# A change to a kernel

A Trainium2 kernel in raw Bass. Each change is traced through the code before it is run; then its result is given, and at the end why.

## The inputs

From the reference program:

~~~python
kernel_name = 'mk_lm_tower_d4_tok_ids256_r4_7a4506'
~~~

The reference program's inputs, by name, type and shape:

~~~text
x: int32 [64, 256]
itok_BS_0_255: int32 [64, 256]
itok_BS_0_511: int32 [64, 256]
itok_BS_0_127: int32 [64, 256]
itok_BS_0_63: int32 [64, 256]
itok_BS_0_3: int32 [64, 256]
L0_tok_E_et: float32 [64, 16]
L0_tok_E_fc: float32 [64, 16]
L0_tok_E_sc: float32 [128, 16]
L0_tok_E_of: float32 [128, 16]
L0_tok_E_tt: float32 [64, 16]
L0_tok_E_rc: float32 [4, 16]
L0_tok_W: float32 [64, 96]
L0_tok_b: float32 [64]
L0_tok_gamma: float32 [64]
L0_tok_beta: float32 [64]
L0_attn_Wq: float32 [64, 64]
L0_attn_Wk: float32 [64, 64]
L0_ffn_gamma: float32 [64]
L0_ffn_beta: float32 [64]
L0_ffn_Wr: float32 [64, 8]
L0_ffn_br: float32 [8]
L0_ffn_W1: float32 [8, 64, 128]
L0_ffn_b1: float32 [8, 128]
L0_ffn_W2: float32 [8, 128, 64]
L0_ffn_b2: float32 [8, 64]
L1_attn_w_qkv: float32 [64, 192]
L1_attn_b_qkv: float32 [192]
L1_attn_w_proj: float32 [64, 64]
L1_attn_b_proj: float32 [64]
L1_ffn_Wr: float32 [64, 8]
L1_ffn_br: float32 [8]
L1_ffn_W1: float32 [8, 64, 128]
L1_ffn_b1: float32 [8, 128]
L1_ffn_W2: float32 [8, 128, 64]
L1_ffn_b2: float32 [8, 64]
L1_ffn_gamma: float32 [64]
L1_ffn_beta: float32 [64]
L2_attn_WQ: float32 [64, 512]
L2_attn_WK: float32 [64, 512]
L2_attn_WV: float32 [64, 512]
L2_attn_Wout: float32 [512, 64]
L2_attn_bout: float32 [64]
L2_ffn_W_gat: float32 [64, 16]
L2_ffn_att_src: float32 [4, 4]
L2_ffn_att_dst: float32 [4, 4]
L2_ffn_b_gat: float32 [16]
L2_ffn_ln_gamma: float32 [16]
L2_ffn_ln_beta: float32 [16]
L2_ffn_W1: float32 [4, 64, 128]
L2_ffn_b1: float32 [4, 128]
L2_ffn_W2: float32 [4, 128, 64]
L2_ffn_b2: float32 [4, 64]
L2_ffn_edge_index: int32 [2, 262144]
L3_attn_w_qkv: float32 [64, 192]
L3_attn_w_proj: float32 [64, 64]
L3_attn_b_proj: float32 [64]
L3_attn_slopes: float32 [8]
L3_ffn_gate_w: float32 [64, 16]
L3_ffn_gate_b: float32 [16]
L3_ffn_w1: float32 [16, 64, 128]
L3_ffn_w2: float32 [16, 64, 128]
L3_ffn_w3: float32 [16, 128, 64]
~~~

## The kernel

This version passes the check below. Parts that the changes do not touch are left out, as marked.

~~~python
from contextlib import ExitStack
import concourse.bass as bass
from concourse import mybir
# ... lines 4 to 10 stand in the diff
AX = mybir.AxisListType
ds = bass.ds
P = 128
D = 64
B, S = 64, 256
TOKENS = B * S
TILES = TOKENS // P
TPB = S // P
# ... lines 19 to 72 left out
def embed(nc, g, ids, tables, W, b):
# ... lines 74 to 77 left out
    NG = len(groups)
# ... lines 79 to 81 left out
    PER_CAST = TOKENS // CASTS
    SEL_DONE = 1 + 2 * NG + 3
    SMALL = 2 + len(tables)
    with Stage(nc, "embed") as st:
        ids32 = g.XT[0:6, :].bitcast(I32)
        idsb = g.X[0:6].rearrange("p t d -> p (t d)").bitcast(BF16)[:, 0:TOKENS]
# ... lines 88 to 96 left out
        parts = st.sb("parts", [P, NG, 3, D], BF16)
# ... lines 98 to 100 left out
        hot = st.sb("hot", [P, 2, NG, 512], BF16)
# ... lines 102 to 114 left out
        with nc.Block() as block:
# ... lines 116 to 124 left out
            def _(pool):
# ... lines 126 to 134 left out
                for n, grp in enumerate(groups):
                    for m in range(2):
                        half = sel[:, n, 64 * m:64 * m + 64]
                        k = grp[m] if len(grp) == 2 else grp[0]
                        then(nc.gpsimd.affine_select(out=half, in_=half, compare_op=ALU.is_equal, fill=0.0, base=-k,
# ... lines 140 to 145 left out
            def _(act):
                for k, t in enumerate(ids):
                    act.dma_start(ids32[k:k + 1, :], t.rearrange("b s -> (b s)").unsqueeze(0)).then_inc(ids_in, 16)
                for i in range(NI):
                    if i >= 2:
                        act.wait_ge(hot_full, 2 * (i - 1))
                    for k in range(2):
                        act.wait_ge(spread_full, 2 * i + k + 1)
                        nc.scalar.copy(spread[:, i % 2, 2 * k:2 * k + 2, :], spread_p[k][:]).then_inc(spread_moved, 1)
            @block.vector
            def _(v):
# ... lines 157 to 188 left out
                vec.tensor_copy(parts[:, :, 2, :], left[:]).then_inc(parts_ready, 1)
# ... lines 190 to 194 left out
                for i in range(NI):
# ... lines 196 to 199 left out
                    for k, s in enumerate((slice(0, WHOLE), slice(WHOLE, NG))):
                        v.wait_ge(spread_moved, 2 * i + k + 1)
                        vec.tensor_scalar(hot[:, i % 2, s, :], spread[:, i % 2, s, :], lane_in[:, k:k + 1], None,
                                          ALU.is_equal).then_inc(hot_full, 1)
# ... lines 204 to 246 left out
def layernorm(nc, g, name, src, gamma=None, beta=None, keep=None, transposed=False, add=None, packed=False, doubled=False, constant=False, edges=None, drained=None, room=None):
    HT = 16
    NI = TILES // (2 * HT)
    N2 = D // 2
    with Stage(nc, name) as st:
# ... lines 252 to 256 left out
        if transposed:
            pt = [st.ps(f"pt{k}", [P, HT // 2 * P]) for k in range(2)]
        params, own = st.sem("params"), st.sem("vec_own")
        var_ready, std_ready = st.sem("var_ready"), st.sem("std_ready")
        normed, turned, evacuated, kept = (st.sem(n) for n in ("normed", "turned", "evacuated", "kept"))
        copies = keep is not None and transposed
        doubled_in = st.sem("doubled_in")
        with nc.Block() as block:
            if doubled:
                @block.sync
                def _(sp):
                    for c in range(2 * NI):
                        sp.wait_ge(evacuated, 4 + 2 * (c + 1))
                        s = slice(c * HT * P, (c + 1) * HT * P)
                        sp.dma_start(g.XT[D:P, s], g.XT[0:D, s]).then_inc(doubled_in, 16)
# ... lines 272 to 282 left out
            def _(v):
# ... lines 284 to 310 left out
                with v.Fori(0, NI) as i:
                    for n, step in enumerate(steps):
                        last = n == len(steps) - 1
                        for k in range(2):
                            s = ds((i * 2 + k) * HT, HT)
                            if n == 0:
                                if transposed:
                                    v.wait_ge(turned, 2 * i + k + 1)
# ... lines 319 to 328 left out
            def _(act):
                act.wait_ge(var_ready, 1)
                nc.scalar.activation(std[:], var[:], ACT.Sqrt, bias=g.eps[:], scale=1.0 / D).then_inc(std_ready, 1)
                if transposed:
# ... lines 333 to 335 left out
                    with act.Fori(0, NI) as i:
                        for k in range(2):
                            if copies:
                                act.wait_ge(normed, 2 * i + k + 1)
                                nc.scalar.copy(keep[:, ds((i * 2 + k) * HT, HT), :], xn[:, k]).then_inc(kept, 1)
                            act.wait_ge(turned, 2 * i + k + 3)
                            if packed:
                                nc.scalar.copy(g.XT[:, ds((i * 2 + k) * (HT // 2) * P, HT // 2 * P)], pt[k][:]).then_inc(evacuated, 2)
                                continue
                            xt = g.XT[0:D, ds((i * 2 + k) * HT * P, HT * P)].rearrange("d (m two q) -> d m two q", two=2, q=P)
                            for odd in range(2):
                                nc.scalar.copy(xt[:, :, odd, :], pt[k][D * odd:D * odd + D, :].rearrange("d (m q) -> d m q", q=P)).then_inc(evacuated, 1)
            if transposed:
                @block.tensor
                def _(pe):
                    pe.sem_inc(turned, 2)
                    with pe.Fori(0, NI) as i:
                        for k in range(2):
# ... lines 354 to 358 left out
                            t.then_inc(turned, 1)
def turned_norm(nc, g, name, src, keep=None, doubled=False, constant=False, known=False, again=None):
    HT = 16
    N2 = D // 2
    BUFS = 4
# ... lines 364 to 372 left out
    with Stage(nc, name) as st:
# ... lines 374 to 379 left out
        pt = [st.ps(f"pt{k}", [P, HT // 2 * P]) for k in range(BUFS)]
        params, own, ones_made, pool_own = (st.sem(n) for n in ("params", "vec_own", "ones_made", "pool_own"))
        var_ready, std_ready, scaled = st.sem("var_ready"), st.sem("std_ready"), st.sem("scaled")
        normed_a, normed_v, normed_p, turned, out_a, out_v, doubled_in = (
            st.sem(n) for n in ("normed_a", "normed_v", "normed_p", "turned", "out_a", "out_v", "doubled_in"))
# ... lines 385 to 391 left out
        def room_free(eng, n, mine):
            at = mine.index(n)
            if keep is None and at >= 2:
                eng.wait_ge(turned, ORDER.index(mine[at - 2]) + 1)
        def scale_known(eng, n):
            eng.wait_ge(scaled, n * HT // QT + 1)
        def out(eng, n, op, done):
            eng.wait_ge(turned, ORDER.index(n) + 1)
# ... lines 400 to 407 left out
        with nc.Block() as block:
            @block.sync
            def _(sp):
# ... lines 411 to 414 left out
                if doubled:
                    for n in ORDER:
# ... lines 417 to 421 left out
                        sp.dma_start(g.XT[D:P, s], g.XT[0:D, s]).then_inc(doubled_in, 16)
                    sp.wait_ge(doubled_in, 16 * len(ORDER))
            @block.gpsimd
            def _(pool):
                if ones:
                    nc.gpsimd.memset(xn[:, :, :, 0:1], 1.0).then_inc(ones_made, 1)
                for at, n in enumerate(BY_POOL):
# ... lines 429 to 432 left out
                    nc.gpsimd.tensor_tensor(to, src[:, s, first:], bc(mean[:, s], 2, D - first), ALU.subtract).then_inc(pool_own, 1)
# ... lines 434 to 543 left out
            def _(pe):
                if ones:
                    pe.wait_ge(ones_made, 1)
                for at, n in enumerate(ORDER):
# ... lines 548 to 559 left out
                    t.then_inc(turned, 1)
def top2_steps(nc, v, link, st, L, G, E, hot, tmp):
# ... lines 562 to 578 left out
    def vector_part():
# ... lines 580 to 584 left out
        nc.vector.tensor_tensor(v2[:], v2[:], v1[:], ALU.subtract).then_inc(diff_ready, 1)
# ... lines 586 to 593 left out
def route(nc, g, name, Wr, br, E, ahead, probs=False):
    with Stage(nc, name) as st:
# ... lines 596 to 607 left out
        hot, tmp = g.X[:, :, 0:E], g.X[:, :, E:2 * E]
        gates = GateSplit(nc, g, st, E, tmp)
        with nc.Block() as block:
            parts = {}
# ... lines 612 to 628 left out
            def _(v):
# ... lines 630 to 637 left out
                if probs:
                    link(nc.vector.tensor_reduce(mx[:], L, AX.X, ALU.max))
                    nc.vector.tensor_tensor(L, L, bc(mx[:], 2, E), ALU.subtract).then_inc(shifted, 1)
# ... lines 641 to 662 left out
class GateSplit:
# ... lines 664 to 666 left out
        self.rest = scratch
        self.pt = [st.ps(f"gt{k}", [P, 8 * P], BF16) for k in range(2)]
        self.split, self.turned, self.moved, self.zeroed = (
            st.sem(n) for n in ("gates_split", "gates_turned", "gates_moved", "gates_zeroed"))
    def gpsimd(self):
        self.nc.gpsimd.memset(self.g.GT[:, TOKENS // 2:].bitcast(F32), 0.0).then_inc(self.zeroed, 1)
    def vector(self, eng, link, G):
# ... lines 674 to 680 left out
        v.tensor_copy(lo, self.rest).then_inc(self.split, 1)
    def tensor(self, pe):
        pe.wait_ge(self.split, 1)
        for c in range(TILES // 16):
# ... lines 685 to 689 left out
            t.then_inc(self.turned, 1)
    def scalar(self, act):
        for c in range(TILES // 16):
            act.wait_ge(self.turned, c + 1)
            self.nc.scalar.copy(self.g.GT[:, c * 8 * P:(c + 1) * 8 * P], self.pt[c % 2][:]).then_inc(self.moved, 1)
# ... lines 695 to 761 left out
def experts(nc, g, name, tables, target=None, hide=0, measure=False):
# ... lines 763 to 770 left out
    with Stage(nc, name) as st:
        if not gated:
            rest = st.sb("b2rest", [P, D])
# ... lines 774 to 786 left out
        with nc.Block() as block:
# ... lines 788 to 792 left out
            def _(pe):
# ... lines 794 to 797 left out
                def hidden(u, w, bank):
                    i, e = divmod(u, E)
                    for odd, half in enumerate(halves):
                        m = nc.tensor.matmul(bank[:, odd, :], w[half, e, :], g.XT[half, i * U:(i + 1) * U], start=True, stop=True)
# ... lines 802 to 856 left out
            def _(act):
                act.wait_ge(loaded, 16 * LOADS)
                def move_y(i):
# ... lines 860 to 862 left out
                    nc.scalar.copy(yT[:], yp[:]).then_inc(y_moved, 1)
# ... lines 864 to 876 left out
            def _(v):
                link = chain(v, own)
                v.wait_ge(loaded, 16 * LOADS)
                if not gated:
                    nc.vector.tensor_copy(b2s[0][:], b2f[:]).then_inc(b2_ready, 1)
                    v.wait_ge(b2_ready, 1)
                    link(nc.vector.tensor_tensor(rest[:], b2f[:], b2s[0][:], ALU.subtract))
                    nc.vector.tensor_copy(b2s[1][:], rest[:]).then_inc(b2_ready, 1)
                    v.wait_ge(b2_ready, 2)
                    link(nc.vector.tensor_tensor(rest[:], rest[:], b2s[1][:], ALU.subtract))
                    nc.vector.tensor_copy(b2s[2][:], rest[:]).then_inc(b2_ready, 1)
# ... lines 888 to 916 left out
                    link(moments(NB - 1))
def allocate(nc, ctx):
    g = Shared()
    def sb(name, shape, dt=F32):
# ... lines 921 to 930 stand in the diff
    g.eps, g.lane = sb("eps", [P, 1]), sb("lane", [P, 1])
    return g
def store(nc, g, out):
    with Stage(nc, "store") as st:
# ... lines 935 to 943 left out
def attn0(nc, g, I):
# ... lines 945 to 947 left out
    with Stage(nc, "attx") as kept:
# ... lines 949 to 951 left out
        with Stage(nc, "atta") as st:
# ... lines 953 to 961 left out
            pt, op = st.ps("pt", [P, TPB, S]), st.ps("op", [P, 512])
            names = ("loaded", "M_made", "M_ready", "ones_set", "t_full", "t_moved", "s_full", "reduced", "max_ready",
                     "prob_ready", "turned", "probT_ready", "o_full", "inverted", "o_added")
            (loaded, M_made, M_ready, ones_set, t_full, t_moved, s_full, reduced, max_ready,
             prob_ready, turned, probT_ready, o_full, inverted, o_added) = (st.sem(n) for n in names)
# ... lines 967 to 969 left out
            with nc.Block() as block:
# ... lines 971 to 981 left out
                def _(pe):
# ... lines 983 to 986 left out
                    def half_x(b, a):
                        return g.XT[halves[a], b * P:(b + 1) * P]
# ... lines 989 to 1004 left out
                    def turn(b):
# ... lines 1006 to 1008 left out
                        for j in range(TPB):
                            for q in range(TPB):
                                m = nc.tensor.transpose(pt[:, j, q * P:(q + 1) * P], prob[:, b % 2, q, j * P:(j + 1) * P], g.ident[:])
                        m.then_inc(turned, 1)
# ... lines 1013 to 1031 left out
                def _(act):
                    def exps(b):
                        act.wait_ge(max_ready, b + 1)
                        if b >= 2:
                            act.wait_ge(turned, b - 1)
# ... lines 1037 to 1040 left out
                    def move_turned(b):
                        act.wait_ge(turned, b + 1)
                        if b >= 2:
                            act.wait_ge(o_full, b - 1)
                        nc.scalar.copy(probT[:, b % 2], pt[:]).then_inc(probT_ready, 1)
                    def move_queries(b):
# ... lines 1047 to 1049 left out
                        nc.scalar.copy(tT[:, b % 2].rearrange("d (a j) -> d a j", a=TPB), t_p[:, :, 0:P]).then_inc(t_moved, 1)
# ... lines 1051 to 1085 left out
def attn2(nc, g, q, I):
    turned_norm(nc, g, "ln_ac", g.H, doubled=True)
    HEADS = 8
# ... lines 1089 to 1092 left out
    with Stage(nc, "attc") as st:
# ... lines 1094 to 1126 left out
        with nc.Block() as block:
# ... lines 1128 to 1151 left out
            def _(pe):
# ... lines 1153 to 1181 left out
                def values(b):
# ... lines 1183 to 1261 left out
            def _(act):
                nc.scalar.preload_act_table_set("natural_log_exp_and_others")
                for n, w in enumerate(("WQ", "WK", "WV")):
                    act.wait_ge(w_turned, n + 1)
                    nc.scalar.copy(wT[w].rearrange("d h c -> d (h c)"), tx[0:D, 0:HEADS * D]).then_inc(w_moved, 1)
# ... lines 1267 to 1303 left out
            def _(v):
# ... lines 1305 to 1313 left out
                vec.tensor_tensor(heads, heads, bc(lnv[0:D, 0].rearrange("p n h a -> p (n h a)")[:, 0:HEADS], 2, D),
                                  ALU.subtract).then_inc(ab_moved, 1)
# ... lines 1316 to 1334 left out
                def shift(b):
                    v.wait_ge(ln_ready, b + 1)
                    vec.scalar_tensor_tensor(r[:, b % 2], lnv[:, b % 2], -1.0 / scale, mx[:, b % 2], ALU.mult,
                                             ALU.subtract).then_inc(r_ready, 1)
# ... lines 1339 to 1375 left out
def attn1(nc, g, I):
    turned_norm(nc, g, "ln_attb", g.H, constant=True)
    HEADS, DH, NEIGHBOURS = 8, 8, 31
    SETS, GROUPS, ROWS = 2, 4, 32
# ... lines 1380 to 1384 left out
    lanes = [slice(ROWS * c, ROWS * c + ROWS) for c in range(GROUPS)]
    with Stage(nc, "attb") as st:
# ... lines 1387 to 1397 left out
        rows = st.sb("rows", [2 * HEADS, 2, P])
# ... lines 1399 to 1414 left out
        with nc.Block() as block:
            @block.sync
            def _(sp):
# ... lines 1418 to 1428 left out
                for b in range(B):
# ... lines 1430 to 1432 left out
                    for u in range(2):
                        for s in range(SETS):
                            at = (u * SETS + s) * GROUPS
                            sp.dma_start(q[DH:P:ROWS, b % NB, s, u, :], rows[at:at + GROUPS, b % 2, :]).then_inc(rows_in[b % 2], 16)
# ... lines 1437 to 1458 left out
            def _(pe):
# ... lines 1460 to 1471 left out
                def values(b):
# ... lines 1473 to 1540 left out
            def _(act):
# ... lines 1542 to 1553 left out
                def move_out(b):
# ... lines 1555 to 1557 left out
                    nc.scalar.copy(o[:, b % 2], o_p).then_inc(o_moved, 1)
# ... lines 1559 to 1566 left out
            def _(v):
# ... lines 1568 to 1594 left out
                def move_rows(b):
                    if b >= 2:
                        v.wait_ge(rows_in[b % 2], 64 * (b // 2))
                    vec.tensor_copy(rows[:, b % 2, :], rows_p).then_inc(rows_ready, 1)
# ... lines 1599 to 1623 left out
def attn3(nc, g, I):
    turned_norm(nc, g, "ln_attd", g.H, known=True)
    HEADS, DH = 8, 8
    SETS, GROUPS, ROWS = 2, 4, 32
    NB = 4
    halves = [slice(0, D), slice(D, P)]
    lanes = [slice(ROWS * c, ROWS * c + ROWS) for c in range(GROUPS)]
    with Stage(nc, "attd") as st:
# ... lines 1632 to 1660 left out
        with nc.Block() as block:
# ... lines 1662 to 1755 left out
            def _(act):
# ... lines 1757 to 1761 left out
                def move_out(b):
# ... lines 1763 to 1765 left out
                    nc.scalar.copy(oT[:, b % 2], o_p).then_inc(o_moved, 1)
# ... lines 1767 to 1849 left out
def route_sequences(nc, g, name, Wr, br, E, ahead):
    capacity = float(-(-TOKENS * 5 // (4 * E)))
    with Stage(nc, name) as st:
        w, bias = st.sb("w", [P, E]), st.sb("bias", [B, E])
        mean = st.sb("mean", [P, B])
        rw, load, hot, tmp, gt = (st.sb(n, [B, 1, E]) for n in ("rw", "load", "hot", "tmp", "gt"))
# ... lines 1856 to 1858 left out
        rest = st.sb("rest", [P, TILES, E])
# ... lines 1860 to 1865 left out
        with nc.Block() as block:
            parts = {}
# ... lines 1868 to 1884 left out
            def _(v):
                link = chain(v, own)
                def softmax(turn):
                    link(nc.vector.tensor_reduce(mx[:], rw[:], AX.XY, ALU.max))
                    nc.vector.tensor_scalar(rw[:], rw[:], mx[:], None, ALU.subtract).then_inc(shifted, 1)
# ... lines 1890 to 1939 left out
class EdgeOrder:
# ... lines 1941 to 1975 left out
        self.at = {"vector": 0, "sync": 0}
# ... lines 1977 to 1986 left out
    def load(self, sp, edges):
        rows = edges.rearrange("two (p f) -> two p f", p=P)
        sp.dma_start(self.bufs[0].bitcast(I32), rows[0]).then_inc(self.loaded, 16)
        sp.dma_start(self.other.bitcast(I32), rows[1]).then_inc(self.loaded, 16)
    def signs(self, v):
        vec = self.nc.vector
# ... lines 1993 to 2002 left out
        vec, n = self.nc.vector, self.at["vector"]
# ... lines 2004 to 2108 left out
HEADS2, CH = 4, 16
TAB = CH + HEADS2
ST = 2 * HEADS2 + CH
class Gat:
    def __init__(self, nc, g, ctx):
# ... lines 2114 to 2117 left out
        self.start_row, self.end_row = (sb(n, [P, TILES], I32) for n in ("start_row", "end_row"))
        self.first_row = sb("first_row", [P, 1], I32)
        self.first_end = sb("first_end", [P, 1], I32)
        self.t_table = nc.dram_tensor("gat_node_table", [TOKENS, TAB], F32).ap()
        self.t_dst = nc.dram_tensor("gat_dst_table", [TOKENS, HEADS2], F32).ap()
        self.t_starts = nc.dram_tensor("gat_starts", [EDGES + TOKENS, HEADS2], F32).ap()
        self.t_state = nc.dram_tensor("gat_states", [EDGES + 1, ST], F32).ap()
        self.t_carry = nc.dram_tensor("gat_carries", [P, ST], F32).ap()
        self.t_end = nc.dram_tensor("gat_end_rows", [TOKENS, 1], I32).ap()
        self.t_edge_dst = nc.dram_tensor("gat_row_ends", [2, P], I32).ap()
# ... lines 2128 to 2134 left out
def table_row(v, link, out, node, tmp):
    link(v.tensor_scalar(out, node, P - 1, 7, ALU.bitwise_and, ALU.logical_shift_left))
    link(v.tensor_scalar(tmp, node, 7, P - 1, ALU.logical_shift_right, ALU.bitwise_and))
    link(v.tensor_tensor(out, out, tmp, ALU.bitwise_or))
def lane_of_nodes(nc, g, q, order):
    with Stage(nc, "ends") as st:
        samples = st.sb("samples", [P, SAMPLES])
        last, low = st.sb("last", [P, 1], I32), st.sb("low", [P, 2], I32)
        parts = st.sb("parts", [P, 2])
        count, hot, tri = st.sb("count", [P, P]), st.sb("hot", [P, 2, P]), st.sb("tri", [P, P])
# ... lines 2145 to 2149 left out
        keys, dst, spare = order.sorted_keys(), order.other.bitcast(I32), order.spare()
        with nc.Block() as block:
# ... lines 2152 to 2167 left out
            def _(pe):
                pe.wait_ge(hot_ready, 2)
                nc.tensor.matmul(count_p[:], hot[:, 0, :], hot[:, 1, :], start=True, stop=True).then_inc(counted, 1)
# ... lines 2171 to 2175 left out
            def _(v):
                vec = nc.vector
                link = chain(v, own)
                link(vec.tensor_scalar(dst, keys.bitcast(I32), NODE_BITS, LOW, ALU.logical_shift_right, ALU.bitwise_and))
# ... lines 2180 to 2182 left out
                link(vec.tensor_scalar(low[:, 1:2], last[:], 7, None, ALU.logical_shift_right))
                link(vec.tensor_copy(parts[:], low[:]))
                v.wait_ge(made, 1)
                for n in range(2):
                    vec.tensor_scalar(hot[:, n, :], iota[:], parts[:, n:n + 1], None, ALU.is_equal).then_inc(hot_ready, 1)
# ... lines 2188 to 2196 left out
                link(vec.tensor_tensor(order.lane[:], order.lane[:], tot[:], ALU.subtract))
# ... lines 2198 to 2200 left out
def locate_runs(nc, g, q, order):
    with Stage(nc, "runs") as st:
        shift, wrap, later = st.sb("shift", [P, P]), st.sb("wrap", [P, P]), st.sb("later", [P, TILES])
        has, end, a, node = (st.sb(n, [P, TILES]) for n in ("has", "end", "a", "node"))
        ends, first_tmp = st.sb("ends", [P, 2], I32), st.sb("first_tmp", [P, 1], I32)
# ... lines 2206 to 2209 left out
        with nc.Block() as block:
            @block.sync
            def _(sp):
                sp.wait_ge(ends_ready, 1)
                with nc.allow_non_contiguous_dma(reason="two columns, turned"):
# ... lines 2215 to 2222 left out
            def _(v):
                vec = nc.vector
                link = chain(v, own)
                keys, dst = q.keys.bitcast(I32), q.dst.bitcast(I32)
# ... lines 2227 to 2232 left out
                link(vec.tensor_scalar(dst, keys, NODE_BITS, LOW, ALU.logical_shift_right, ALU.bitwise_and))
# ... lines 2234 to 2245 left out
                link(vec.tensor_tensor(a[:], start[:], node[:], ALU.subtract))
                link(vec.tensor_tensor(a[:], a[:], has[:], ALU.mult))
                link(vec.tensor_tensor(a[:], a[:], node[:], ALU.add))
                link(vec.tensor_copy(q.start_row[:], a[:]))
                table_row(vec, link, q.first_row[:], ends[:, 0:1], first_tmp[:])
                link(vec.tensor_tensor(q.keep[:, 1:], dst[:, 1:], dst[:, :-1], ALU.is_equal))
# ... lines 2252 to 2258 stand in the diff
BLOCKS = 4
LOW_PLACES = TILES // BLOCKS
LOW_BITS = LOW_PLACES.bit_length() - 1
HOT_COLUMNS = CHUNKS * ON_PE
class HotPlaces:
    def __init__(self, nc, g, q, st):
        self.nc, self.g = nc, g
        room = g.XT[:, TOKENS // 2:TOKENS // 2 + 3 * 1024].rearrange("p (k n) -> p k n", k=3)
        self.src = q.src_row.bitcast(I32).rearrange("p (n c) -> p n c", c=CHUNK)[:, :, BY_DMA:]
        self.whole, self.place = room[:, 0, 0:HOT_COLUMNS], room[:, 1, 0:HOT_COLUMNS]
        self.blocks = [(at, min(P, HOT_COLUMNS - at)) for at in range(0, HOT_COLUMNS, P)]
        self.turned = room[:, 2].bitcast(F16)[:, 0:len(self.blocks) * P]
        self.pt = st.ps("places", [P, 2 * 512])
        self.table = q.t_place
        self.split, self.placed, self.places_turned, self.places_moved, self.places_out = (
            st.sem(n) for n in ("split", "placed", "places_turned", "places_moved", "places_out"))
        self.OUT = 32
    def vector(self, v):
        vec = self.nc.vector
        whole = self.whole.bitcast(I32)
        vec.tensor_scalar(whole.rearrange("p (n c) -> p n c", c=ON_PE), self.src, LOW_BITS, None,
                          ALU.logical_shift_right).then_inc(self.split, 1)
        v.wait_ge(self.split, 1)
        vec.tensor_copy(self.place, whole).then_inc(self.placed, 1)
    def tensor(self, pe):
        pe.wait_ge(self.placed, 1)
        for n, (at, width) in enumerate(self.blocks):
            m = self.nc.tensor.transpose(self.pt[0:width, n * P:(n + 1) * P], self.place[:, at:at + width], self.g.ident[:])
        m.then_inc(self.places_turned, 1)
    def scalar(self, act):
# ... lines 2289 to 2295 stand in the diff
        sp.wait_ge(self.places_moved, 1)
        sp.dma_start(self.table[0:at, :].rearrange("(b c) e -> c b e", c=P),
                     self.turned[:, 0:full * P].rearrange("p (b e) -> p b e", e=P)).then_inc(self.places_out, 16)
        sp.dma_start(self.table[at:at + width, :], self.turned[0:width, full * P:]).then_inc(self.places_out, 16)
def node_logits(nc, g, q, W, att_src, att_dst):
    with Stage(nc, "nodes") as st:
        w = st.sb("w", [P, CH])
        att = st.sb("att", [P, 2, CH])
        prod = st.sb("prod", [P, TILES, CH])
        zeros = st.sb("zeros", [P, (EDGES + TOKENS) * HEADS2 // P // 4])
        first = st.sb("first", [P, HEADS2])
        lane_end = st.sb("lane_end", [P, 1], I32)
        neutral = st.sb("neutral", [1, ST])
        hp = st.ps("h", [P, 2, TILES // 2, CH])
# ... lines 2310 to 2314 left out
        with nc.Block() as block:
# ... lines 2316 to 2339 left out
            def _(pe):
                pe.wait_ge(loaded, 64)
                for t in range(TILES):
                    half, c = slice(D * (t % 2), D * (t % 2) + D), t // 2
                    m = nc.tensor.matmul(hp[:, t % 2, c, :], g.XT[half, c * P:(c + 1) * P], w[half, :], start=True, stop=True)
# ... lines 2345 to 2350 left out
            def _(v):
# ... lines 2352 to 2359 left out
                h = q.table[:, :, 0:CH]
                link(vec.tensor_copy(h.rearrange("p (m two) c -> p two m c", two=2), hp[:]))
                for n, logits in enumerate((q.table[:, :, CH:TAB], q.a_dst[:])):
# ... lines 2363 to 2387 left out
class RunningSoftmax:
    def __init__(self, st, parts, C, decay=None, reset=None):
        self.C = C
        self.diff = st.sb("diff", [parts, 2, C, HEADS2])
        self.reset = st.sb("reset", [parts, C]) if reset is None else reset
        self.decay = st.sb("decay", [parts, C, HEADS2]) if decay is None else decay
        self.addend = st.sb("addend", [parts, C, HEADS2 + CH])
    def maxima(self, v, link, out, before, e, keep):
# ... lines 2396 to 2400 left out
        v.tensor_tensor(self.diff[:, 0], e, out[:, :, 0:HEADS2], ALU.subtract)
        v.tensor_tensor(self.diff[:, 1, 0, :], before[:, 0:HEADS2], out[:, 0, 0:HEADS2], ALU.subtract)
        link(v.tensor_tensor(self.diff[:, 1, 1:], out[:, 0:C - 1, 0:HEADS2], out[:, 1:C, 0:HEADS2], ALU.subtract))
        return v.tensor_scalar(self.diff[:, 1], self.diff[:, 1], 0.0, None, ALU.min)
    def sums(self, v, link, out, before, keep, values, weights=None):
# ... lines 2406 to 2412 left out
        for h in range(HEADS2):
            m = v.tensor_tensor(self.addend[:, :, HEADS2 + 4 * h:HEADS2 + 4 * h + 4], values[:, :, 4 * h:4 * h + 4],
                                bc(w[:, :, h], 2, 4), ALU.mult)
        link(m)
        for c in range(HEADS2 + CH):
            h = c if c < HEADS2 else (c - HEADS2) // 4
            m = v.tensor_tensor_scan(out[:, :, HEADS2 + c], self.decay[:, :, h], self.addend[:, :, c],
                                     before[:, HEADS2 + c:HEADS2 + c + 1], ALU.mult, ALU.add)
        return m
def leaky(v, out, x):
    return v.scalar_tensor_tensor(out, x, 0.2, x, ALU.mult, ALU.max)
# ... lines 2424 to 2430 stand in the diff
    with Stage(nc, "edges") as st:
        starts = st.sb("starts", [P, 2, C, HEADS2])
        idx = st.sb("idx", [P, 2, C], I32)
        inp_m, acc_m, reset = (st.sb(n, [P, HEADS2, W]) for n in ("inp_m", "acc_m", "reset"))
        inp_s, acc_s = (st.sb(n, [P, HEADS2, 1 + PERH, W]) for n in ("inp_s", "acc_s"))
        diff = st.sb("diff", [P, 2, HEADS2, C])
        lanes = st.sb("lanes", [P, GROUPS, PER_GROUP, P], F16)
        att = st.sb("att", [P, CH])
        nodes_i, nodes = st.sb("nodes_i", [P, BLOCKS], I32), st.sb("nodes", [P, BLOCKS])
        pow2 = st.sb("pow2", [P, LOW_BITS], I32)
        own_p = st.ps("own_p", [P, 3 * 512])
        decay = own_p[:, 0:HEADS2 * (1 + PERH) * W].rearrange("p (h j t) -> p h j t", h=HEADS2, j=1 + PERH)
        keep, bits = st.sb("keep", [P, C]), st.sb("bits", [P, LOW_BITS, ON_PE], I32)
        state = g.GT[:].bitcast(F32)[:, 0:2 * C * ST].rearrange("p (k c r) -> p k c r", k=2, r=ST)
        hot = g.hot_room[:].rearrange("p (s b t e) -> p s b t e", s=2, b=BLOCKS, t=PER_GROUP)
# ... lines 2446 to 2452 stand in the diff
        a_dst = g.XT[:, at:at + 2 * HEADS2 * C].rearrange("p (k h t) -> p k h t", k=2, h=HEADS2)
        places = q.t_place.rearrange("c e -> (c e)")
        banks = [st.ps(f"bank{m}", [P, WIDE]) for m in range(BANKS)]
        (split, numbered, powers, att_in, hot_ready, bank_full, fetched_in, halved, selected, pe_passed, act_passed, dve_passed) = (
            st.sem(n) for n in ("split", "numbered", "powers", "att_in", "hot_ready", "bank_full", "fetched_in", "halved", "selected",
# ... lines 2458 to 2463 left out
        with nc.Block() as block:
            @block.sync
            def _(sp):
# ... lines 2467 to 2471 left out
                def columns(n, j):
                    if not (isinstance(n, int) and n == 0):
                        sp.wait_ge(hot_ready, (n - 1) * GROUPS + j + 1)
                    at = (n * ON_PE + j * PER_GROUP) * P
                    sp.dma_start(lanes[:, j].rearrange("p t e -> p (t e)"),
                                 places[ds(at, PER_GROUP * P)].partition_broadcast(P)).then_inc(lanes_in[j], 16)
# ... lines 2478 to 2501 left out
            def _(pool):
                nc.gpsimd.iota(nodes_i[:], pattern=[[1, BLOCKS]], base=0, channel_multiplier=BLOCKS).then_inc(numbered, 1)
                for s in range(LOW_BITS):
                    nc.gpsimd.memset(pow2[:, s:s + 1], LOW >> (s + 1)).then_inc(powers, 1)
                with pool.Fori(0, NI) as i:
                    for k in range(2):
                        pool.wait_ge(idx_ready, 2 * i + k + 1)
                        wait_apart(pool, rows_used, 2 * i + k + 1, passed)
                        for c in range(BY_DMA):
                            nc.gpsimd.indirect_dma_start(
                                out=rows[:, k, c, :], out_offset=None, in_=q.t_table,
                                in_offset=bass.IndirectOffsetOnAxis(ap=idx[:, k, c:c + 1], axis=0)).then_inc(gathered[k], 16)
            @block.tensor
            def _(pe):
                def fetch(n, j, k):
                    wait_apart(pe, hot_ready, n * GROUPS + j + 1, pe_passed)
                    for t in range(PER_GROUP):
# ... lines 2519 to 2529 stand in the diff
                            fetch(2 * i + k, j, k)
            @block.scalar
            def _(act):
                act.sem_inc(fetched_in, BANKS)
                act.sem_inc(state_ready, 1)
                def take(n, j, k):
# ... lines 2536 to 2542 stand in the diff
                    nc.scalar.activation(inp_s[:, :, 0, 1:], diff[:, 0], ACT.Exp).then_inc(exped, 1)
                    nc.scalar.activation(decay[:, :, :, 1:], bc(diff[:, 1], 2, 1 + PERH), ACT.Exp).then_inc(exped, 1)
                def states(c, k, i):
                    act.wait_ge(stored[k], 16 * i + 16)
                    act.wait_ge(sums_ready, c + 1)
                    by_time = state[:, k].rearrange("p c r -> p r c")
                    nc.scalar.copy(by_time[:, 0:HEADS2, :], acc_m[:, :, 1:])
                    nc.scalar.copy(by_time[:, HEADS2:2 * HEADS2, :], acc_s[:, :, 0, 1:])
                    nc.scalar.copy(by_time[:, 2 * HEADS2:, :].rearrange("p (h e) c -> p h e c", h=HEADS2),
# ... lines 2552 to 2569 left out
            def _(v):
                vec = nc.vector
                PER = 7
                src_row = q.src_row.bitcast(I32)
                def fetch(c, k):
                    return vec.tensor_copy(idx[:, k], src_row[:, ds(c * C, C)])
                def low_bits(c):
                    at = src_row[:, ds(c * C + BY_DMA, ON_PE)]
                    return vec.tensor_tensor(bits[:], bc(at, 1, LOW_BITS), bc(pow2[:], 2, ON_PE), ALU.bitwise_and)
# ... lines 2579 to 2585 stand in the diff
                        prepare(n, j + 2, k)
# ... lines 2587 to 2593 stand in the diff
                    for s in range(LOW_BITS - 1):
                        w = LOW >> (s + 1)
                        vec.copy_predicated(at[:, :, :, 0:w], taken(s, w), at[:, :, :, w:2 * w]).then_inc(halved, 1)
                        v.wait_ge(halved, s + 1)
                    vec.tensor_copy(to, at[:, :, :, 0]).then_inc(halved, 1)
                    v.wait_ge(halved, LOW_BITS)
                    v.sem_clear(halved)
                    vec.copy_predicated(to, bc(bits[:, LOW_BITS - 1, j * PER_GROUP:(j + 1) * PER_GROUP], 2, CH),
                                        at[:, :, :, 1]).then_inc(selected, 1)
                def maxima(c, k, i, more):
# ... lines 2604 to 2616 left out
                    values = rows[:, k, BY_DMA:, 0:CH]
                    prod = inp_s[:, :, 1:, 1:1 + ON_PE].rearrange("p h e t -> p t h e")
                    link(vec.tensor_tensor(prod, values.rearrange("p t (h e) -> p t h e", h=HEADS2),
                                           bc(att[:].rearrange("p (h e) -> p h e", h=HEADS2), 1, ON_PE), ALU.mult))
                    link(vec.reduce_sum(rows[:, k, BY_DMA:, CH:TAB], prod, AX.X))
# ... lines 2622 to 2627 left out
                    link(vec.tensor_tensor(e, rows[:, k, :, CH:TAB].rearrange("p t h -> p h t"), a_dst[:, k], ALU.add))
# ... lines 2629 to 2631 left out
                    vec.tensor_tensor(diff[:, 0], e, acc_m[:, :, 1:], ALU.subtract)
                    link(vec.tensor_tensor(diff[:, 1], acc_m[:, :, 0:C], acc_m[:, :, 1:], ALU.subtract))
                    vec.scalar_tensor_tensor(diff[:, 1], diff[:, 1], 0.0, reset[:, :, 1:], ALU.min, ALU.add).then_inc(diff_ready, 1)
                    assert link.count[0] == PER
                def sums(c, k):
                    vec.tensor_copy(inp_s[:, :, :, 0], acc_s[:, :, :, C])
                    v.wait_ge(exped, 2 * c + 2)
                    values = rows[:, k, :, 0:CH].rearrange("p t (h e) -> p h e t", h=HEADS2)
                    vec.tensor_tensor(inp_s[:, :, 1:, 1:], values, bc(inp_s[:, :, 0, 1:], 2, PERH), ALU.mult).then_inc(rows_used, 1)
# ... lines 2641 to 2649 left out
                v.sem_inc(rows_used, 2)
                v.sem_inc(selected, 2)
                for k in range(2):
                    fetch(k, k).then_inc(idx_ready, 1)
                v.wait_ge(powers, LOW_BITS)
# ... lines 2655 to 2675 stand in the diff
                for j in range(GROUPS):
                    select(0, j, 0)
                    ahead(0, j, 0)
                def step(c, k, i, more):
                    last = isinstance(c, int) and c == CHUNKS - 1
# ... lines 2681 to 2694 left out
def carry_states(nc, g, q):
    with Stage(nc, "carry") as st:
# ... lines 2697 to 2699 left out
        ends = st.sb("ends", [1, 2, P], I32)
        whole, cont = st.sb("whole", [1, P]), st.sb("cont", [1, P])
        mine, prior = st.sb("mine", [P, 1], I32), st.sb("prior", [P, 1], I32)
# ... lines 2703 to 2705 left out
        part = st.sb("part", [P, HEADS2 + CH])
# ... lines 2707 to 2711 left out
        with nc.Block() as block:
# ... lines 2713 to 2739 left out
            def _(v):
# ... lines 2741 to 2747 left out
                link(vec.tensor_tensor(whole[:], ends[:, 0, :], ends[:, 1, :], ALU.is_equal))
                link(vec.tensor_tensor(cont[:, 1:], ends[:, 0, 1:], ends[:, 1, :-1], ALU.is_equal))
                link(vec.tensor_tensor(cont[:], cont[:], whole[:], ALU.mult))
# ... lines 2751 to 2756 left out
                link(vec.tensor_tensor(joins[:], mine[:], prior[:], ALU.is_equal))
# ... lines 2758 to 2763 left out
                link(vec.tensor_tensor(weight[:, 0, :], carry[:, 0:HEADS2], merged[:, 0:HEADS2], ALU.subtract))
                vec.tensor_tensor(weight[:, 1, :], first[:, 0:HEADS2], merged[:, 0:HEADS2], ALU.subtract).then_inc(diff_ready, 1)
                v.wait_ge(weighed, 1)
                link(vec.tensor_scalar(weight[:, 0, :], weight[:, 0, :], joins[:], None, ALU.mult))
                for to, values, n in ((part[:], carry, 0), (merged[:, HEADS2:], first, 1)):
                    vec.tensor_tensor(to[:, 0:HEADS2], values[:, HEADS2:2 * HEADS2], weight[:, n, :], ALU.mult)
                    link(vec.tensor_tensor(to[:, HEADS2:].rearrange("p (h e) -> p h e", h=HEADS2),
                                           values[:, 2 * HEADS2:].rearrange("p (h e) -> p h e", h=HEADS2),
                                           bc(weight[:, n, :], 2, CH // HEADS2), ALU.mult))
                vec.tensor_tensor(merged[:, HEADS2:], merged[:, HEADS2:], part[:], ALU.add).then_inc(merged_ready, 1)
                v.wait_ge(merged_ready, 1)
def node_gates(nc, g, q, b_gat, gamma, beta, ahead):
    E = 4
    GROUPS = 4
    GT = TILES // GROUPS
    with Stage(nc, "gates") as st:
# ... lines 2780 to 2783 left out
        num = st.sb("num", [P, TILES, CH])
        part = flat[:, TILES * ST:TILES * (ST + CH)].rearrange("p (t c) -> p t c", c=CH)
        params = st.sb("params", [P, 3, CH])
        mean = st.sb("mean", [P, TILES])
        L, G = (st.sb(n, [P, TILES, E]) for n in ("L", "G"))
        hot, tmp = (g.XT[:, at:at + TILES * E].rearrange("p (t e) -> p t e", e=E) for at in (TOKENS // 2, TOKENS // 2 + TILES * E))
# ... lines 2790 to 2793 left out
        with nc.Block() as block:
            parts = {}
# ... lines 2796 to 2801 left out
            def _(v):
                vec = nc.vector
                link = chain(v, own)
                link(vec.tensor_tensor(own_e[:], q.table[:, :, CH:TAB], q.a_dst[:], ALU.add))
                link(leaky(vec, own_e[:], own_e[:]))
                v.wait_ge(loaded, 48)
                for n in range(GROUPS):
# ... lines 2809 to 2811 left out
                    vec.tensor_tensor(diff[:, n, 0], run[:, s, 0:HEADS2], m[:, s], ALU.subtract)
                    vec.tensor_tensor(diff[:, n, 1], own_e[:, s], m[:, s], ALU.subtract).then_inc(diff_ready, 1)
# ... lines 2814 to 2843 left out
            def _(act):
# ... lines 2845 to 2848 left out
                nc.scalar.activation(mean[:], mean[:], ACT.Sqrt, bias=g.eps[:], scale=1.0 / CH).then_inc(std_ready, 1)
# ... lines 2850 to 2930 left out
~~~

## The check

Each version is built for the chip and then run in the instruction-level simulator with its race detector on. The run must end, and the outputs must be finite and agree with the reference within bounds. A version can fail by a data race, a semaphore race, a deadlock, NaN or inf, wrong values, a read of memory that it has not written, or a refusal by the build. The simulator fills memory that was never written with NaN and refuses most reads of bytes that still belong to an earlier tile.

## Change 1, to the kernel above

~~~diff
--- before.py
+++ after.py
@@ -4,7 +4,6 @@
 F32 = mybir.dt.float32
 BF16 = mybir.dt.bfloat16
 F16 = mybir.dt.float16
-F32R = mybir.dt.float32r
 I32 = mybir.dt.int32
 ACT = mybir.ActivationFunctionType
 ALU = mybir.AluOpType
@@ -921,10 +920,10 @@
         return ctx.enter_context(nc.sbuf_tensor(name, shape, dt))
     g.H = sb("H", [P, TILES, D])
     g.X = sb("X", [P, TILES, D])
-    g.part_room = nc.alloc_sbuf_tensor_at("part_room", [P, TOKENS // 4], F32R, offset=nc.sbuf_base - TOKENS * D * 4 // P)
+    g.part_room = nc.alloc_sbuf_tensor_at("part_room", [P, 3 * TOKENS // 8], BF16, offset=nc.sbuf_base - TOKENS * D * 4 // P)
     g.XT = sb("XT", [P, TOKENS])
     g.GT = sb("GT", [P, TOKENS], BF16)
-    g.hot_room = nc.alloc_sbuf_tensor_at("hot_room", [P, 5 * 1024], F32R, offset=nc.sbuf_base - 2 * TOKENS + 12 * 1024)
+    g.hot_room = nc.alloc_sbuf_tensor_at("hot_room", [P, 5 * 1024], BF16, offset=nc.sbuf_base - 2 * TOKENS + 12 * 1024)
     g.ident, g.ones = sb("ident", [P, P]), sb("ones", [P, P])
     g.identb = sb("identb", [P, P], BF16)
     g.stats = sb("stats", [P, TILES, 6])
@@ -2252,7 +2251,7 @@
                 link(vec.memset(q.keep[:, 0:1], 0.0))
                 table_row(vec, link, q.src_row.bitcast(I32), keys, dst)
 CHUNK = 64
-GROUPS, PER_GROUP = 5, 5
+GROUPS, PER_GROUP = 4, 5
 ON_PE = GROUPS * PER_GROUP
 BY_DMA = CHUNK - ON_PE
 CHUNKS = ROW // CHUNK
@@ -2289,7 +2288,8 @@
         act.wait_ge(self.places_turned, 1)
         full, (_, width) = len(self.blocks) - 1, self.blocks[-1]
         for a, b, rows in ((0, 512, P), (512, full * P, P), (full * P, (full + 1) * P, width)):
-            m = self.nc.scalar.copy(self.turned[0:rows, a:b], self.pt[0:rows, a:b])
+            if b > a:
+                m = self.nc.scalar.copy(self.turned[0:rows, a:b], self.pt[0:rows, a:b])
         m.then_inc(self.places_moved, 1)
     def sync(self, sp):
         full, (at, width) = len(self.blocks) - 1, self.blocks[-1]
@@ -2424,7 +2424,7 @@
 def edge_softmax(nc, g, q, att_src):
     C, W = CHUNK, CHUNK + 1
     NI = CHUNKS // 2
-    PARTS, BANKS = 2, 5
+    PARTS, BANKS = 3, 5
     LOW = LOW_PLACES
     WIDE = LOW * CH
     PERH = CH // HEADS2
@@ -2446,7 +2446,7 @@
         parts = g.part_room[:].rearrange("p (s b c u) -> p s b c u", s=PARTS, b=BLOCKS, c=CH)
         fetched = g.XT[:, TOKENS // 2:TOKENS // 2 + 2 * PER_GROUP * WIDE].rearrange(
             "p (s t c u) -> p s t c u", s=2, t=PER_GROUP, c=CH)
-        whole = g.XT[:, TOKENS // 2:TOKENS // 2 + TILES * CH].rearrange("p (b c u) -> p b c u", b=BLOCKS, c=CH)
+        rest = g.XT[:, TOKENS // 2:TOKENS // 2 + TILES * CH].rearrange("p (b c u) -> p b c u", b=BLOCKS, c=CH)
         at = TOKENS // 2 + 2 * PER_GROUP * WIDE
         rows = g.XT[:, at:at + 2 * C * TAB].rearrange("p (k c r) -> p k c r", k=2, r=TAB)
         at += 2 * C * TAB
@@ -2519,11 +2519,11 @@
                         pe.wait_ge(fetched_in, n * ON_PE + j * PER_GROUP + t + 1)
                         for b in range(BLOCKS):
                             for p in range(PARTS):
-                                m = nc.tensor.matmul(banks[t % BANKS][:], hot[:, (k + j) % 2, b, t, :],
+                                m = nc.tensor.matmul(banks[t % BANKS][:], hot[:, (k * GROUPS + j) % 2, b, t, :],
                                                      parts[:, p, b].rearrange("p c u -> p (c u)"),
                                                      start=b == 0 and p == 0, stop=b == BLOCKS - 1 and p == PARTS - 1)
                         m.then_inc(bank_full, 1)
-                pe.wait_ge(split, 3)
+                pe.wait_ge(split, 2 * PARTS - 1)
                 with pe.Fori(0, NI) as i:
                     for k in range(2):
                         for j in range(GROUPS):
@@ -2536,7 +2536,7 @@
                     wait_apart(act, selected, n * GROUPS + j + 1, act_passed)
                     for t in range(PER_GROUP):
                         act.wait_ge(bank_full, n * ON_PE + j * PER_GROUP + t + 1)
-                        nc.scalar.copy(fetched[:, (k + j) % 2, t].rearrange("p c u -> p (c u)"),
+                        nc.scalar.copy(fetched[:, (k * GROUPS + j) % 2, t].rearrange("p c u -> p (c u)"),
                                        banks[t % BANKS][:]).then_inc(fetched_in, 1)
                 def exps(c):
                     act.wait_ge(diff_ready, c + 1)
@@ -2579,7 +2579,7 @@
                 def prepare(n, j, k):
                     v.wait_ge(lanes_in[j], 16 * n + 16)
                     for b in range(BLOCKS):
-                        m = vec.tensor_scalar(hot[:, (k + j) % 2, b], lanes[:, j], nodes[:, b:b + 1], None, ALU.is_equal)
+                        m = vec.tensor_scalar(hot[:, (k * GROUPS + j) % 2, b], lanes[:, j], nodes[:, b:b + 1], None, ALU.is_equal)
                     m.then_inc(hot_ready, 1)
                 def ahead(n, j, k):
                     if j + 2 < GROUPS:
@@ -2587,7 +2587,7 @@
                     elif not (isinstance(n, int) and n == CHUNKS - 1):
                         prepare(n + 1, j + 2 - GROUPS, 1 - k)
                 def select(n, j, k):
-                    at = fetched[:, (k + j) % 2]
+                    at = fetched[:, (k * GROUPS + j) % 2]
                     to = rows[:, k, BY_DMA + j * PER_GROUP:BY_DMA + (j + 1) * PER_GROUP, 0:CH]
                     taken = lambda s, w: bc(bc(bits[:, s, j * PER_GROUP:(j + 1) * PER_GROUP], 2, CH), 3, w)
                     wait_apart(v, fetched_in, n * ON_PE + (j + 1) * PER_GROUP + BANKS, dve_passed)
@@ -2655,21 +2655,22 @@
                 low_bits(0).then_inc(cleared, 1)
                 values = q.table[:, :, 0:CH].rearrange("p (b u) c -> p b c u", b=BLOCKS)
                 for b in range(BLOCKS):
-                    m = vec.tensor_scalar(whole[:, b].bitcast(I32), values[:, b].bitcast(I32), 12, 12, ALU.logical_shift_right,
-                                          ALU.logical_shift_left)
+                    m = vec.tensor_copy(parts[:, 0, b], values[:, b])
                 m.then_inc(split, 1)
-                v.wait_ge(split, 1)
-                for b in range(BLOCKS):
-                    m = vec.tensor_copy(parts[:, 0, b], whole[:, b])
-                m.then_inc(split, 1)
-                for b in range(BLOCKS):
-                    m = vec.tensor_tensor(parts[:, 1, b], values[:, b], whole[:, b], ALU.subtract)
-                m.then_inc(split, 1)
+                for p in range(1, PARTS):
+                    v.wait_ge(split, 2 * p - 1)
+                    for b in range(BLOCKS):
+                        m = vec.tensor_tensor(rest[:, b], values[:, b] if p == 1 else rest[:, b], parts[:, p - 1, b], ALU.subtract)
+                    m.then_inc(split, 1)
+                    v.wait_ge(split, 2 * p)
+                    for b in range(BLOCKS):
+                        m = vec.tensor_copy(parts[:, p, b], rest[:, b])
+                    m.then_inc(split, 1)
                 v.wait_ge(numbered, 1)
                 vec.tensor_copy(nodes[:], nodes_i[:]).then_inc(numbered, 1)
                 v.wait_ge(numbered, 2)
                 v.wait_ge(cleared, 6)
-                v.wait_ge(split, 3)
+                v.wait_ge(split, 2 * PARTS - 1)
                 v.wait_ge(att_in, 16)
                 prepare(0, 0, 0)
                 prepare(0, 1, 0)
~~~

### Trace

1. Hunks in order.
- The `F32R` name goes.
- `part_room` becomes `[P, 3 * TOKENS // 8]` BF16 and `hot_room` becomes BF16 with the same 5120 columns. Both are aliases placed over X and GT.
- `GROUPS` goes from 5 to 4, so `ON_PE` is 20 and `BY_DMA` is 44.
- `HotPlaces.scalar` skips an empty slice.
- `PARTS` goes from 2 to 3.
- `whole` becomes `rest` in XT.
- The slot index becomes `(k * GROUPS + j) % 2` in `fetch`, `take`, `prepare` and `select`.
- The tensor queue's wait on `split` becomes `2 * PARTS - 1`.
- The vector split of the table is rewritten as three bf16 parts.

2. Removed name. Could some unprinted line still use `F32R`? The printed uses were the two allocations, and both changed. The omitted lines cannot be examined, and no printed line is left with the name.

3. Room for the aliases.
- `parts` needs 3 * 4 * 16 * 32 = 6144 elements, and 3 * 16384 / 8 = 6144. That is 12288 bytes, against 16384 before, from the start of the 32768-byte X.
- `hot` needs 2 * 4 * 5 * 128 = 5120 elements, or 10240 bytes. GT takes 32768 bytes, and `hot_room` starts 12288 bytes into it.
- `state` uses 2 * 64 * 24 = 3072 floats, exactly 12288 bytes, so it ends where `hot` begins. `hot` ends at 22528, inside GT.
Both footprints shrink without moving their start.

4. `HotPlaces` geometry. `CHUNKS` is defined from a `ROW` that is not printed. The passing version needed a non-empty slice (512, full * P), and its 25 * CHUNKS columns had to fit the 1024 of `pt`, so CHUNKS lies between 26 and 40. It is even because the loop goes by pairs.
- With 32 chunks, HOT_COLUMNS = 640: five blocks, all 128 wide, `full` = 4, `width` = 128.
- The scalar copies are (0, 512), then (512, 512), which is skipped, then (512, 640) with 128 rows.
- `m` is set by the last one, so `places_moved` is still incremented once.
- `sync` stores rows 0 to 511 from `turned[:, 0:512]` and rows 512 to 639 from `turned[0:128, 512:]`; two DMAs match `OUT` = 32.
Is a column of `turned` read that no copy wrote? The two copies cover 0 to 639, so none is.

5. Columns of a chunk. `self.src` takes `[:, :, BY_DMA:]`, 20 columns from 44, and `whole` is viewed with c=ON_PE. `columns` reads at `(n * ON_PE + j * PER_GROUP) * P`; for n=31, j=3 it covers rows 635 to 639, the last of the table. `low_bits` starts at `c * C + BY_DMA` for 20 columns, ending at 64. `select` writes rows 44 + 5j; j=3 gives 59 to 63. The gather loop covers 0 to 43. The 64 places are split without gap or overlap. The wait on `gathered` stands in omitted lines.

6. Slots. Is the parity the same as the global group number's?
- Group number g = 4n + j, and k = n % 2, so `(k * 4 + j) % 2` is j % 2, the same parity as g.
- The old `(k + j) % 2` would have given slot 1 to both (0,3) and (1,0); with the new form these are 1 and 0.
- All four users have the new form. In `ahead`, j=2 prepares (n+1, 0, 1-k): slot 0, the slot of j=2. j=3 prepares (n+1, 1): slot 1.
`select(n, j, k)` comes before `ahead` in the printed start. It waits for `fetched_in` at n*20 + (j+1)*5 + 5; for (0,0) that is 10, five initial plus five copies. Each copy followed `bank_full`, so the matmuls reading that slot of `hot` had finished. Reuse of `hot` is ordered.

7. Reuse of `fetched`. `take` for g waits for `selected` at g + 1, with 2 given at the start. g=2 needs 3, which is `select` of group 0 complete; both use slot 0. A middle trip, n=16, j=0, waits for 65: groups 0 to 62 selected, and the slot's previous user is 62. The last, g=127, waits for 128: group 125, same slot. The body of `wait_apart` is unprinted, but its arguments scale with GROUPS.

8. Banks. `WIDE` = 512 floats, one 2 KiB bank each: five for `banks` and three for `own_p`, eight in all. Column t uses bank t % 5, and PE waits for `fetched_in` at g*5 + t + 1, so the prior group's copy from that bank is done. A chain is now 12 matmuls, with `start` only at b=0, p=0 and `stop` at b=3, p=2. The Trainium skill's PSUM page says the first matmul of a group clears the written bits of its bank and later ones add; one group per bank keeps this sound.

9. The split, counted:
- `parts[:, 0]` copied: split 1.
- p=1: wait 1; `rest = values - parts[0]`: 2; wait 2; `parts[1]` copied: 3.
- p=2: wait 3; `rest = rest - parts[1]`: 4; wait 4; `parts[2]` copied: 5.
Both final waits are for 5. Every read of a fresh result has a wait; the Trainium skill's VectorE page says that the DRAIN does not make a same-engine read-after-write safe. The in-place subtract at p=2 reads `rest` after 2 and `parts[1]` after 3, with output and input exactly coincident. Increments sit on the last of four instructions, and the VectorE queue is strict FIFO by the skill.

10. `rest` lies on `fetched`, XT columns 8192 to 10239. Can ACT write `fetched` before the last read of `rest`? The first `take` needs `bank_full`, whose matmul follows PE's wait for split 5, incremented by that last read. Closed. `rest` covers the same columns as the former `whole`, so its start against earlier stages is not moved.

11. Operands and values. Stationary `hot` and moving `parts` are both BF16 now; output is F32 in PSUM. `tensor_scalar` compares F16 lanes with an F32 pointer scalar and writes 0 or 1, exact in BF16. The subtract mixes F32 and BF16 inputs; the engine computes in fp32. Three bf16 parts of 8 significant bits hold about 24 bits, against the former 12-bit cut plus remainder; the one-hot sum adds only one node's three parts. Precision is kept.

12. Remaining sizes. `lanes`, `bits` and `prod` shrink with GROUPS or ON_PE. `lanes[:, j]` is refilled after `hot_ready` reaches (n-1)*4 + j + 1, which is `prepare(n-1, j)`. The first chunk's preparations follow with `prepare(0, 0, 0)` and `prepare(0, 1, 0)`, and `ahead` gives 2 and 3.

13. Weighing. No fault was found in the printed lines. The riskiest new access is the two-slot reuse of `hot` and `fetched` with an even group count; `(k * GROUPS + j) % 2` in all four places closes it. Next is `rest` under `fetched`, closed by the tensor queue's `pe.wait_ge(split, 2 * PARTS - 1)`. What remains uncertain is unprinted: the wait on `gathered`, the body of `step` and the creation of `lanes_in`. The forecast is a pass.

Verdict before the run: it passes the check (chance of passing: 86 in 100).

### Result

The version passed the check. It also gave the right result on a Trainium2 chip.

## Why change 1 passed

A near version failed with a data race:

~~~text
RaceCondition: Single-core race (core 0)
WRITE(hot_room_50) without proper synchronization with prior op READ(hot_room_50) which is PE instruction #12601, but this WRITE is only synchronized with PE instructions through #12598.
Prior Instruction I-33599 :  PE Matmult out=[dt.float32@edges_bank0_set:[[512, 128], [1, 512]]] in=[dt.bfloat16@part_room_49_set+4096:[[6144, 128], [1, 512]], dt.bfloat16@hot_room_50_set+2560:[[5120, 128], [1, 128]]] start_tensor_calc=False stop_tensor_calc=False tile_size=(128, 128) tile_position=(0, 0) 
[cut]
~~~

From that version to this one:

~~~diff
--- before.py
+++ after.py
@@ -2520,5 +2520,5 @@
                         for b in range(BLOCKS):
                             for p in range(PARTS):
-                                m = nc.tensor.matmul(banks[t % BANKS][:], hot[:, (k + j) % 2, b, t, :],
+                                m = nc.tensor.matmul(banks[t % BANKS][:], hot[:, (k * GROUPS + j) % 2, b, t, :],
                                                      parts[:, p, b].rearrange("p c u -> p (c u)"),
                                                      start=b == 0 and p == 0, stop=b == BLOCKS - 1 and p == PARTS - 1)
@@ -2537,5 +2537,5 @@
                     for t in range(PER_GROUP):
                         act.wait_ge(bank_full, n * ON_PE + j * PER_GROUP + t + 1)
-                        nc.scalar.copy(fetched[:, (k + j) % 2, t].rearrange("p c u -> p (c u)"),
+                        nc.scalar.copy(fetched[:, (k * GROUPS + j) % 2, t].rearrange("p c u -> p (c u)"),
                                        banks[t % BANKS][:]).then_inc(fetched_in, 1)
                 def exps(c):
@@ -2580,5 +2580,5 @@
                     v.wait_ge(lanes_in[j], 16 * n + 16)
                     for b in range(BLOCKS):
-                        m = vec.tensor_scalar(hot[:, (k + j) % 2, b], lanes[:, j], nodes[:, b:b + 1], None, ALU.is_equal)
+                        m = vec.tensor_scalar(hot[:, (k * GROUPS + j) % 2, b], lanes[:, j], nodes[:, b:b + 1], None, ALU.is_equal)
                     m.then_inc(hot_ready, 1)
                 def ahead(n, j, k):
@@ -2588,5 +2588,5 @@
                         prepare(n + 1, j + 2 - GROUPS, 1 - k)
                 def select(n, j, k):
-                    at = fetched[:, (k + j) % 2]
+                    at = fetched[:, (k * GROUPS + j) % 2]
                     to = rows[:, k, BY_DMA + j * PER_GROUP:BY_DMA + (j + 1) * PER_GROUP, 0:CH]
                     taken = lambda s, w: bc(bc(bits[:, s, j * PER_GROUP:(j + 1) * PER_GROUP], 2, CH), 3, w)
~~~

The fragile place is the alternation of the two slots of `hot` and `fetched` across a chunk boundary. `ahead(n, j, k)` prepares two groups on, right after a `select` that waits for `fetched_in` at `n * ON_PE + (j + 1) * PER_GROUP + BANKS`, of which `BANKS` are given at the start and the rest are copies through group (n, j), so it is ordered only with matmuls through group (n, j). That is safe only if slots follow the global group number. With five groups `(k + j) % 2` did; with four, (0,3) and (1,0) both get slot 1. `(k * GROUPS + j) % 2` gives 1 and 0.

The near run shows the collision. The named read has `hot_room` offset 2560, which is slot 1, b=0, t=0 counted in elements, and `part_room` offset 4096, p=2, b=0. It is therefore the third matmul of a slot-1 group, and #12598 is three earlier, likely the last matmul of (n,2). The unnamed write is likely `prepare(n + 1, 0, 1)` after `select(n, 2, 0)`, into the slot (n,3) is still reading. `fetched` had the same collision by the code: `take(1, 0, 1)` waits for `selected` 5, three selects plus the initial two, while (0,3) is unselected. No message shows that one.

The rule comes from the code and the message: a wait orders a write only after the reads it covers, here the matmuls that the counted copies had waited for.

The trace in hindsight. Step 6 decided it: it found that the old index gives "slot 1 to both (0,3) and (1,0)" and checked that all four users changed; step 7 checked the order of reuse of `fetched` under the new index. Recounts agree: 10 for `select(0, 0, 0)`, 65 and 128 in step 7, split 5 in step 9, 22528 bytes in step 3. Step 4 took 32 chunks as a case, since `ROW` is not printed; its range 26 to 40 is sound. Steps 2, 5, 6 and 7 lean on left-out lines: other uses of `F32R`, the wait on `gathered`, the body of `step`, and `wait_apart`. The pass settles these for the simulator, and the chip result, reported separately, was right too.

To carry over. When the number of groups per outer pass changes parity, recompute the two-slot index for the last group of one pass and the first of the next, in every producer and consumer, against the exact group the wait covers.
